# A change to a kernel

A Trainium2 kernel in raw Bass. Each change is traced through the code before it is run; then its result is given, and at the end why.

## The inputs

The reference program's inputs, by name, type and shape:

~~~text
L0_attn_x: float32 [8, 512, 512]
L0_attn_W_DQ: float32 [128, 512]
L0_attn_W_UQ: float32 [2048, 128]
L0_attn_W_QR: float32 [1024, 128]
L0_attn_W_DKV: float32 [128, 512]
L0_attn_W_UK: float32 [2048, 128]
L0_attn_W_UV: float32 [2048, 128]
L0_attn_W_KR: float32 [64, 512]
L0_attn_W_O: float32 [512, 2048]
L0_ffn_gate_w: float32 [8, 512]
L0_ffn_W: float32 [512, 512]
L0_ffn_atoms: float32 [64, 4096]
L0_ffn_expert_atom_weights: float32 [8, 64]
L0_ffn_importance: float32 [8, 4096]
L0_ffn_mask_idx: int32 [4096]
L0_c: float32 [8, 512]
L0_wmod: float32 [512, 3072]
~~~

## The kernel

This version passes the check below. Parts that the changes do not touch are left out, as marked.

~~~python
from contextlib import ExitStack
import concourse.bass as bass
from concourse import mybir
F32 = mybir.dt.float32
F32R = mybir.dt.float32r
I32 = mybir.dt.int32
U32 = mybir.dt.uint32
ALU = mybir.AluOpType
ACT = mybir.ActivationFunctionType
AX = mybir.AxisListType
B, S, D = 8, 512, 512
H, DH, DR, L = 16, 128, 64, 128
P = 128
NT = S // P
KT = D // P
E, NS, NA = 8, 4096, 64
ST = NS // P
NPAIR = H // 2
# ... lines 19 to 22 left out
SCAT_B = ST // B
GROUPS = [[(0, 0)], [(1, 0), (3, S - P)], [(2, 0)]]
GCOLS = [S, S, S - 2 * P]
GOFF = [0, S, 2 * S]
PCOLS = sum(GCOLS)
PE_ORDER = [(0, 0, 0), (1, 1, 0), (1, 3, S - P), (2, 2, 0)]
STEPS = 4
NEWTON = 3 + 3 * STEPS
def linker(eng, semaphore, base, apart=None):
    count = [0]
# ... lines 33 to 39 stand in the diff
def build(nc, x, wd, wuq, wuk, wuv, wqr, wo, gate, w, atoms, eaw, imp, idx_col, idx_row, c, wmod, consts, out):
    ctx = ExitStack()
    with ctx:
        def sb(name, shape, dt=F32):
            return ctx.enter_context(nc.sbuf_tensor(name, shape, dt))
        def sem(name):
            return ctx.enter_context(nc.semaphore(name))
        head_w = nc.dram_tensor("head_w", [H, P, 4, P], F32, kind="Internal").ap()
        gates_d = nc.dram_tensor("gates_d", [B, 2 * D], F32, kind="Internal").ap()
        x1_d = nc.dram_tensor("x1_d", [B * S, D], F32, kind="Internal").ap()
# ... lines 50 to 57 left out
        ow = take(2 * H * D).rearrange("p (s h n) -> p s h n", s=2, h=H)
# ... lines 59 to 67 left out
        h1r = arena[:, 2 * H * D:2 * H * D + 2 * KT * S].rearrange("p (s k n) -> p s k n", s=2, k=KT)
# ... lines 69 to 74 left out
        ident, ones, later = con[:, 4, 0:P], con[:, 4, P:2 * P], con[:, 4, 2 * P:3 * P]
        iota8, trash = con[:, 4, 3 * P:3 * P + 8], con[:, 4, 3 * P + 8:3 * P + 9]
        work = sb("work", [P, 3 * NT * D])
        xb, xn, acc = (work[:, n * NT * D:(n + 1) * NT * D].rearrange("p (t n) -> p t n", t=NT) for n in range(3))
        rows = work[:, NT * D:3 * NT * D].bitcast(I32)
        rawf = work[:, NT * D:2 * NT * D].rearrange("p (u n) -> p u n", u=2)
        mrow, mrow2 = work[0:B, 2 * NT * D:2 * NT * D + 2 * D], work[0:B, 2 * NT * D + 2 * D:3 * NT * D]
# ... lines 82 to 95 left out
        modT = sb("modT", [P, 4, KT, B])
        modb = sb("modb", [P, 4, KT])
        gate_sb = sb("gate_sb", [P, KT, E])
        cT = sb("cT", [P, 4, KT, B])
        atoms_sb = wdr_f = None
        went = sb("went", [P, ST, E])
        went2 = sb("went2", [P, ST, E])
        wcur = sb("wcur", [P, SCAT_B, E])
# ... lines 104 to 106 left out
        sidx = sb("sidx", [P, 4, ST], I32)
        sidf = sb("sidf", [P, 5, ST])
        dest = sb("dest", [P, ST], U32)
        dcur = sb("dcur", [P, SCAT_B], U32)
        eq = attn32[:, :].rearrange("p (u a n) -> p u a n", u=2, a=2)
# ... lines 112 to 118 left out
        sig = clipped[:, 0:3 * ST * E].rearrange("p (a t e) -> p a t e", a=3, e=E)
        ps = ctx.enter_context(nc.psum_tensor("ps", [P, 8, S], F32))
        SC = [ps[:, 0, :], ps[:, 1, :], ps[:, 2, :]]
        QP, RP, VP, LP, OP = ps[:, 3, :], ps[:, 4, :], ps[:, 5, :], ps[:, 6, :], ps[:, 7, :]
        names = """con_in c_in wd_in wd_hi wd_lo g_in silu_e silu mod_in modT_mm modT_ev row_mm row_ev gates_out
            raw_in setA setB set_hi set_lo set_out
            eaw_in at_in at_mm imp_in imp_e sm_e sm sm_tr smT_ev ent idx_in rows_in eq eq_mm dest zero_set zero_out scat cur later x1g
            x_in ga_in modb norm tr h1_ev h1_hi h1_lo cq_mm ck_mm kr_mm cq_hi cq_lo ck_hi ck32 ck_lo ckt_mm ckt_hi ckt_lo kr_t kr_hi kr_lo
            q_mm qr_mm q_hi q_lo qr_t qr_hi qr_lo s_mm s_clip e32 e_hi e_lo pv_mm l_mm rec v_norm a_hi a_lo o_mm o_add acc0 x1 x1_out
# ... lines 128 to 133 stand in the diff
        block = ctx.enter_context(nc.Block())
        x_t = x.rearrange("(b t p) d -> b p t d", t=NT, p=P)
        x1_t = x1_d.rearrange("(b t p) d -> b p t d", t=NT, p=P)
        x1_tile = x1_d.rearrange("(n p) d -> n p d", p=P)
        out_tile = out.rearrange("(n p) d -> n p d", p=P)
        wmod_t = wmod.rearrange("(k p) (g n) -> g p k n", p=P, g=6)
        wuq_t, wuk_t, wuv_t = (a.rearrange("(h d) l -> h d l", d=DH) for a in (wuq, wuk, wuv))
        wo_t = wo.rearrange("(h d) n -> h d n", d=DH)
        table_k = table_d[0:D * D, :].rearrange("(k p r) e -> k p (r e)", k=KT, p=P)
        xt = [xb[:, u, :] for u in range(2)]
        xnt = [xb[:, 2 + u, :] for u in range(2)]
        yt = [xn[:, u, :] for u in range(2)]
        accE = [xn[:, 2 + u, :] for u in range(2)]
        tab = work[:, NT * D:3 * NT * D]
        wrow = clipped[:, 0:D]
        ewf = big[:, :].rearrange("p (u n) -> p u n", u=4)[:, 0:2, :]
# ... lines 150 to 155 stand in the diff
            sp.dma_start(sig[:, 0, :, :].rearrange("p t e -> p (t e)"), imp).then_inc(s["imp_in"], 16)
            sp.dma_start(atoms_sb, atoms[:, 0:NS // 2]).then_inc(s["at_in"], 16)
# ... lines 158 to 189 stand in the diff
            sp.wait_ge(s["gates_out"], 16)
# ... lines 191 to 200 stand in the diff
                    for j in range(2):
# ... lines 202 to 253 stand in the diff
                    h = b * H + p * 2
                    low_rope(h, 0)
                    low_attn(h - 2, 0)
                    low_rope(h + 1, 1)
# ... lines 258 to 269 stand in the diff
            act.wait_ge(s["c_in"], 16)
            act.activation(cT[:, 1, :, :], cT[:, 0, :, :], ACT.Exp, scale=-1.0).then_inc(s["silu_e"], 1)
# ... lines 272 to 317 stand in the diff
                high_query(h + 1, 1)
                exps(h, 0)
                high_query(h + 2, 0)
                exps(h + 1, 1)
                high_attn(h, 0)
                with act.Fori(1, NPAIR - 1) as p:
                    h = b * H + p * 2
# ... lines 325 to 329 left out
                    high_attn(h, 0)
                h = b * H + (H - 2)
                high_query(h + 1, 1)
                exps(h, 0)
                high_attn(h - 1, 1)
                exps(h + 1, 1)
                high_attn(h, 0)
# ... lines 337 to 356 stand in the diff
            def split3(o, wgt, act_, first=True, last=True):
                pe.matmul(o, wgt(0), act_(0), start=first, stop=False)
# ... lines 359 to 379 stand in the diff
                    for k in range(KT):
                        mm = pe.matmul((QP, RP)[g // 3][0:B, :], cT[:, 3, k, :], xb[:, k, :], start=(k == 0), stop=(k == KT - 1))
                else:
                    n = g if g < 2 else g - 1
                    for m in range(KT):
                        for k in range(KT):
# ... lines 386 to 414 stand in the diff
                    keys = slice(i * P, (i + 1) * P)
                    split3(o, lambda k: ckT[:, k, keys], lambda k: qs[:, parity, k, i * P:S], last=False)
# ... lines 417 to 426 stand in the diff
                for n, (g, i, c0) in enumerate(PE_ORDER):
                    cols = slice(GOFF[g] + c0, GOFF[g] + c0 + S - i * P)
                    for k in range(2):
                        mm = pe.matmul(LP[:, i * P:S], onesr, prob[:, parity, k, cols], start=(n == 0 and k == 0), stop=(n == 3 and k == 1))
# ... lines 431 to 444 stand in the diff
                        mm = pe.transpose(bank[:, t * P:(t + 1) * P], xn[:, t, k * P:(k + 1) * P], ident)
                    mm.then_inc(s["tr"], 1)
                banks = [QP, RP, VP, LP]
# ... lines 448 to 474 stand in the diff
                    pair = b * NPAIR + p
                    queries(h + 1, 1, pair)
                    for g in range(3):
                        scores(h, 0, g)
                    values(h - 1, 1)
                    queries(h + 2, 0, pair + 1)
                    for g in range(3):
                        scores(h + 1, 1, g)
                        project(pair - 1, p - 1, g)
                    project(pair - 1, p - 1, 3)
                    values(h, 0)
                h = b * H + (H - 2)
                pair = b * NPAIR + (NPAIR - 1)
                queries(h + 1, 1, pair)
                for g in range(3):
                    scores(h, 0, g)
                values(h - 1, 1)
                for g in range(3):
                    scores(h + 1, 1, g)
                    project(pair - 1, NPAIR - 2, g)
                project(pair - 1, NPAIR - 2, 3)
                values(h, 0)
# ... lines 497 to 524 stand in the diff
                            mm.then_inc(s["e_mm"], 1)
        @block.vector
        def _(dve):
            V = nc.vector
            link = linker(dve, s["ch0"], 0)
            dve.wait_ge(s["con_in"], 16)
            V.tensor_copy(onesr, ones).then_inc(s["ones_r"], 1)
# ... lines 532 to 546 stand in the diff
            link(V.tensor_scalar(sidx[:, 2, :], sidx[:, 0, :], COL_BITS, None, ALU.logical_shift_right))
            link(V.tensor_tensor(sidx[:, 3, :], sidx[:, 1, :], sidx[:, 2, :], ALU.bitwise_or))
            link(V.tensor_copy(sidf[:, 0, :], sidx[:, 3, :]))
# ... lines 550 to 565 stand in the diff
            link(V.tensor_scalar(sidf[:, 3, :], sidf[:, 2, :], 0.0, None, ALU.is_gt))
            link(V.tensor_scalar(sidf[:, 2, :], sidf[:, 0, :], trash, None, ALU.subtract))
# ... lines 568 to 580 stand in the diff
            for n, bank in enumerate((QP, RP)):
                row, aux = mrow[:, n * D:(n + 1) * D], mrow2[:, n * D:(n + 1) * D]
                link(V.tensor_scalar(row, bank[0:B, :], 0.0, 2.0, ALU.is_ge, ALU.mult))
                link(V.tensor_scalar(row, row, 1.0, None, ALU.subtract))
# ... lines 585 to 595 stand in the diff
                bits = nr.bitcast(I32)
                link(V.tensor_scalar(v, mv[:, t0:t0 + n, 1], EPS, None, ALU.add))
                link(V.tensor_scalar(bits[:, 2, t0:t0 + n], bits[:, 0, t0:t0 + n], 1, None, ALU.logical_shift_right))
                link(V.tensor_scalar(bits[:, 1, t0:t0 + n], bits[:, 2, t0:t0 + n], -1.0, float(0x5F3759DF), ALU.mult, ALU.add))
                for step in range(STEPS):
                    link(V.scalar_tensor_tensor(out=a, in0=y, scalar=-0.5, in1=y, op0=ALU.mult, op1=ALU.mult))
                    link(V.tensor_tensor(a, a, v, ALU.mult))
# ... lines 603 to 617 stand in the diff
                                                 in1=bound[:, 0:n], op0=ALU.max, op1=ALU.min)
# ... lines 619 to 634 stand in the diff
            with dve.Fori(0, B) as b:
                link = linker(dve, s["ch1"], b * K1, apart)
                V.tensor_copy(modb[:, :, :], modT[:, :, :, b]).then_inc(s["modb"], 1)
                dve.wait_ge(s["x_in"], b * 16 + 16)
                for t in range(NT):
                    link(V.bn_stats(st6[:, t, :], xb[:, t, :]))
                    link(V.bn_aggr(mv[:, t, :], st6[:, t, :]))
                inverse_root(link, 0, NT)
# ... lines 643 to 661 stand in the diff
                low_query(h, 0)
                rotate(h + 1)
                low_query(h + 1, 1)
                for g in range(3):
                    clip(h, g)
                for g in range(3):
                    low_prob(h, 0, g)
                rotate(h + 2)
                low_query(h + 2, 0)
                for g in range(3):
                    clip(h + 1, g)
# ... lines 673 to 679 stand in the diff
                    pair = b * NPAIR + p
                    rotate(h + 1)
                    low_query(h + 1, 1)
                    for g in range(3):
                        clip(h, g)
                    for g in range(3):
# ... lines 686 to 689 left out
                    for g in range(3):
                        clip(h + 1, g)
                        add_out(pair - 1, g)
                    for g in range(3):
                        low_prob(h + 1, 1, g)
                    add_out(pair - 1, 3)
                    normalise(h)
                h = b * H + (H - 2)
                pair = b * NPAIR + (NPAIR - 1)
# ... lines 699 to 705 left out
                for g in range(3):
                    clip(h + 1, g)
                    add_out(pair - 1, g)
                for g in range(3):
                    low_prob(h + 1, 1, g)
                add_out(pair - 1, 3)
                normalise(h)
                normalise(h + 1)
# ... lines 714 to 732 stand in the diff
                V.tensor_copy(modb[:, :, :], modT[:, :, :, b]).then_inc(s["modb2"], 1)
                dve.wait_ge(s["gb_in"], b * 16 + 16)
                apart(dve)
                with dve.Fori(0, NT // 2) as m:
                    for u in range(2):
                        t = b * NT + m * 2 + u
                        link = linker(dve, s["ch2"], t * K2, apart)
                        dve.wait_ge(s["xt_in"], (b * NT + m * 2) * 16 + 32)
                        link(V.bn_stats(st6[:, u, :], xt[u]))
# ... lines 742 to 773 stand in the diff
    import numpy as np
    import concourse.bacc as bacc
    from concourse.bass_utils import run_bass_kernel_spmd as run
    def g(name):
        return np.asarray(inputs[name])
    def rope_rows(a):
# ... lines 780 to 798 left out
    wqr = g("L0_attn_W_QR").reshape(H, DR, L)
    wqr = np.concatenate([wqr, rope_rows(wqr)], axis=1).transpose(0, 2, 1)
    idx = g("L0_ffn_mask_idx")
    arrays = {
        "x": g("L0_attn_x").reshape(B * S, D), "wd": wd, "wuq": g("L0_attn_W_UQ"), "wuk": g("L0_attn_W_UK"), "wuv": g("L0_attn_W_UV"),
        "wqr": wqr, "wo": g("L0_attn_W_O").T, "gate": g("L0_ffn_gate_w").T, "w": g("L0_ffn_W").T, "atoms": g("L0_ffn_atoms"),
        "eaw": g("L0_ffn_expert_atom_weights"),
        "imp": g("L0_ffn_importance").reshape(E, ST, P).transpose(2, 1, 0).reshape(P, ST * E),
        "idx_col": idx.reshape(ST, P).T, "idx_row": idx, "c": g("L0_c").T, "wmod": g("L0_wmod"), "consts": consts,
# ... lines 808 to 811 left out
    args.append(nc.dram_tensor("out_0", (B * S, D), F32, kind="ExternalOutput").ap())
    build(nc, *args)
    r = run(nc, [arrays], core_ids=[0])
    return r.results[0]["out_0"].reshape(B, S, D)
~~~

## The check

Each version is built for the chip and then run in the instruction-level simulator with its race detector on. The run must end, and the outputs must be finite and agree with the reference within bounds. A version can fail by a data race, a semaphore race, a deadlock, NaN or inf, wrong values, a read of memory that it has not written, or a refusal by the build. The simulator fills memory that was never written with NaN and refuses most reads of bytes that still belong to an earlier tile.

## Change 1, to the kernel above

~~~diff
--- before.py
+++ after.py
@@ -33,7 +33,7 @@
     def link(ins):
         count[0] += 1
         ins.then_inc(semaphore, 1)
-        eng.wait_ge(semaphore, base + count[0])
+        eng.wait_ge(semaphore, base + (count[0] + 1))
         if apart:
             apart(eng)
     return link
@@ -128,6 +128,9 @@
             ch0 ch1 ch2 tab_in w_in ew_f ew_hi ew_lo gb_in modb2 xt_in xnorm2 tr2 h_ev h_hi h_lo lg_mm lg_d lg_e gates
             passed e_mm e_acc y y_out ones_r""".split()
         s = {n: sem(n) for n in names}
+        counters = [n for n in names if not n.endswith(("_in", "_out")) and n not in ("scat", "passed")]
+        def need(eng, name, n):
+            eng.wait_ge(s[name], n + 1)
         def apart(eng):
             eng.sem_inc(s["passed"], 1)
         w_slot = [sem("head_w_in0"), sem("head_w_in1")]
@@ -150,6 +153,8 @@
         @block.sync
         def _(sp):
             sp.dma_start(con[:, :, :], consts).then_inc(s["con_in"], 16)
+            for name in counters:
+                sp.sem_inc(s[name], 1)
             sp.dma_start(smx[:, 0, :], eaw).then_inc(s["eaw_in"], 16)
             sp.dma_start(sidx[:, 0, :], idx_col).then_inc(s["idx_in"], 16)
             sp.dma_start(rows, idx_row.partition_broadcast(P)).then_inc(s["rows_in"], 16)
@@ -158,32 +163,32 @@
             sp.dma_start(cT[:, 0, :, :], c.rearrange("(k p) b -> p k b", p=P)).then_inc(s["c_in"], 16)
             sp.dma_start(wdraw, wd.rearrange("(k p) g n -> p k g n", p=P)).then_inc(s["wd_in"], 16)
             sp.dma_start(gate_sb[:, :, :], gate.rearrange("(k p) e -> p k e", p=P)).then_inc(s["g_in"], 16)
-            sp.wait_ge(s["zero_set"], 1)
+            need(sp, "zero_set", 1)
             for k in range(KT):
                 sp.dma_start(table_k[k].rearrange("p (r n) -> p r n", n=S),
                              recip.rearrange("p (r n) -> p r n", r=1).broadcast_to([P, E, S])).then_inc(s["zero_out"], 16)
             sp.dma_start(table_d[D * D:D * D + P, :], recip[:, 0:E]).then_inc(s["zero_out"], 16)
-            sp.wait_ge(s["at_mm"], 1)
+            need(sp, "at_mm", 1)
             sp.dma_start(atoms_sb, atoms[:, NS // 2:NS]).then_inc(s["at_in"], 16)
-            sp.wait_ge(s["at_mm"], 2)
+            need(sp, "at_mm", 2)
             for g in range(6):
                 if g:
-                    sp.wait_ge(s["modT_mm"], g)
+                    need(sp, "modT_mm", g)
                 sp.dma_start(xb, wmod_t[g]).then_inc(s["mod_in"], 16)
-            sp.wait_ge(s["row_ev"], 2)
+            need(sp, "row_ev", 2)
             sp.dma_start(gates_d, mrow).then_inc(s["gates_out"], 16)
-            sp.wait_ge(s["dest"], 1)
+            need(sp, "dest", 1)
             def head_raw(h, u, stored):
                 for n, src in enumerate((wuq_t, wuk_t, wuv_t)):
                     sp.dma_start(rawf[:, u, n * L:(n + 1) * L], src[h]).then_inc(s["raw_in"], 16)
                 sp.dma_start(rawf[:, u, 3 * L:3 * L + D], wo_t[h]).then_inc(s["raw_in"], 16)
                 sp.dma_start(rawf[:, u, 3 * L + D:4 * L + D], wqr[h]).then_inc(s["raw_in"], 16)
             with sp.Fori(0, H) as h:
-                sp.wait_ge(s["set_hi"], h * 3)
-                sp.wait_ge(s["set_lo"], h * 3)
+                need(sp, "set_hi", h * 3)
+                need(sp, "set_lo", h * 3)
                 head_raw(h, 0, None)
-                sp.wait_ge(s["set_hi"], h * 3 + 3)
-                sp.wait_ge(s["set_lo"], h * 3 + 3)
+                need(sp, "set_hi", h * 3 + 3)
+                need(sp, "set_lo", h * 3 + 3)
                 sp.dma_start(head_w[h], wstage.bitcast(F32)).then_inc(s["set_out"], 16)
                 sp.wait_ge(s["set_out"], h * 16 + 16)
                 apart(sp)
@@ -191,10 +196,10 @@
             for slot in range(2):
                 sp.dma_start(hw[:, slot].bitcast(F32), head_w[slot]).then_inc(w_slot[slot], 16)
             def next_weights(used, head, slot):
-                sp.wait_ge(s["qr_mm"], used)
+                need(sp, "qr_mm", used)
                 sp.dma_start(hw[:, slot].bitcast(F32), head_w[head]).then_inc(w_slot[slot], 16)
             with sp.Fori(0, B) as b:
-                sp.wait_ge(s["x1"], b)
+                need(sp, "x1", b)
                 sp.dma_start(xb, x_t[b]).then_inc(s["x_in"], 16)
                 sp.dma_start(grow[:, :], gates_d[b, 0:D].partition_broadcast(P)).then_inc(s["ga_in"], 16)
                 with sp.Fori(0, NPAIR - 1) as p:
@@ -202,52 +207,54 @@
                         next_weights(b * H + p * 2 + (j + 1), p * 2 + (j + 2), j)
                 for j in range(2):
                     next_weights(b * H + (H - 1 + j), j, j)
-                sp.wait_ge(s["x1"], b + 1)
+                need(sp, "x1", b + 1)
                 sp.dma_start(x1_t[b], acc).then_inc(s["x1_out"], 16)
             sp.wait_ge(s["x1_out"], B * 16)
             for slot in range(2):
                 sp.wait_ge(w_slot[slot], 16 * (B * NPAIR + 1))
             sp.wait_ge(s["scat"], 16 * ST)
+            need(sp, "acc0", B + 1)
             with sp.Fori(0, KT) as k:
-                sp.wait_ge(s["ew_lo"], k * E)
+                need(sp, "ew_lo", k * E)
                 sp.dma_start(tab, table_k[k]).then_inc(s["tab_in"], 16)
                 sp.dma_start(wrow, w.rearrange("(k p) n -> k p n", p=P)[k]).then_inc(s["w_in"], 16)
-            sp.wait_ge(s["ew_lo"], KT * E)
+            need(sp, "ew_lo", KT * E)
             with sp.Fori(0, B) as b:
-                sp.wait_ge(s["y"], b * NT)
+                need(sp, "y", b * NT)
                 sp.dma_start(grow[:, :], gates_d[b, D:2 * D].partition_broadcast(P)).then_inc(s["gb_in"], 16)
                 with sp.Fori(0, NT // 2) as m:
-                    sp.wait_ge(s["y"], b * NT + m * 2)
+                    need(sp, "y", b * NT + m * 2)
                     for u in range(2):
                         sp.dma_start(xt[u], x1_tile[b * NT + m * 2 + u]).then_inc(s["xt_in"], 16)
                     for u in range(2):
-                        sp.wait_ge(s["y"], b * NT + m * 2 + (u + 1))
+                        need(sp, "y", b * NT + m * 2 + (u + 1))
                         sp.dma_start(out_tile[b * NT + m * 2 + u], yt[u]).then_inc(s["y_out"], 16)
+                    sp.wait_ge(s["y_out"], (b * NT + m * 2 + 2) * 16)
+                    apart(sp)
             sp.wait_ge(s["y_out"], 16 * B * NT)
         @block.gpsimd
         def _(pool):
             pool.memset(recip[:, :], 0.0).then_inc(s["zero_set"], 1)
             pool.wait_ge(s["zero_out"], 16 * (KT + 1))
-            pool.wait_ge(s["dest"], 1)
+            need(pool, "dest", 1)
             pool.wait_ge(s["gates_out"], 16)
             def low_rope(head, parity):
-                pool.wait_ge(s["qr_hi"], head + 1)
+                need(pool, "qr_hi", head + 1)
                 pool.tensor_tensor(qs[:, parity, 3, :], qrot, qs[:, parity, 2, :].bitcast(F32), ALU.subtract).then_inc(s["qr_lo"], 1)
             def low_attn(head, j):
-                pool.wait_ge(s["a_hi"], head + 1)
+                need(pool, "a_hi", head + 1)
                 pool.tensor_tensor(attn[:, j, 1, :], attn32[:, :], attn[:, j, 0, :].bitcast(F32), ALU.subtract).then_inc(s["a_lo"], 1)
+            pool.memset(acc, 0.0).then_inc(s["acc0"], 1)
             with pool.Fori(0, B) as b:
-                pool.wait_ge(s["x1_out"], b * 16)
-                apart(pool)
-                pool.memset(acc, 0.0).then_inc(s["acc0"], 1)
                 pool.tensor_copy(dcur[:, :], dest[:, bass.ds(b * SCAT_B, SCAT_B)]).then_inc(s["cur"], 1)
                 pool.tensor_copy(wcur[:, :, :], went2[:, bass.ds(b * SCAT_B, SCAT_B), :]).then_inc(s["cur"], 1)
-                pool.wait_ge(s["cur"], b * 2 + 2)
+                need(pool, "cur", b * 2 + 2)
+                apart(pool)
                 for n in range(SCAT_B):
-                    pool.wait_ge(s["scat"], (b * SCAT_B + n) * 16)
-                    apart(pool)
                     pool.indirect_dma_start(table_d, bass.IndirectOffsetOnAxis(ap=dcur[:, n:n + 1], axis=0), wcur[:, n, :], None,
                                             compute_op=ALU.add).then_inc(s["scat"], 16)
+                    pool.wait_ge(s["scat"], (b * SCAT_B + (n + 1)) * 16)
+                    apart(pool)
                 low_rope(b * H, 0)
                 low_rope(b * H + 1, 1)
                 with pool.Fori(1, NPAIR) as p:
@@ -258,12 +265,14 @@
                     low_attn(h - 1, 1)
                 low_attn(b * H + (H - 2), 0)
                 low_attn(b * H + (H - 1), 1)
-                pool.wait_ge(s["scat"], (b * SCAT_B + SCAT_B) * 16)
+                pool.wait_ge(s["x1_out"], b * 16 + 16)
+                apart(pool)
+                pool.memset(acc, 0.0).then_inc(s["acc0"], 1)
         @block.scalar
         def _(act):
             def copy(dst, src, done):
                 act.activation(dst, src, ACT.Copy).then_inc(s[done], 1)
-            act.wait_ge(s["sm"], 1)
+            need(act, "sm", 1)
             act.activation(smx[:, 1, :], smx[:, 0, :], ACT.Exp, bias=sms[:, 0:1], accum_out=sms[:, 1:2]).then_inc(s["sm_e"], 1)
             act.wait_ge(s["imp_in"], 16)
             act.activation(sig[:, 1, :, :], sig[:, 0, :, :], ACT.Exp, scale=-1.0).then_inc(s["imp_e"], 1)
@@ -272,46 +281,45 @@
             act.wait_ge(s["wd_in"], 16)
             copy(wdr[:, 0], wdraw, "wd_hi")
             with act.Fori(0, H) as h:
-                act.wait_ge(s["set_out"], h * 16)
                 act.wait_ge(s["raw_in"], h * 80 + 80)
                 copy(wstage[:, 2, :], rawf[:, 0, 3 * L + D:4 * L + D], "set_hi")
-                act.wait_ge(s["setA"], h + 1)
+                need(act, "setA", h + 1)
                 copy(wstage[:, 0, :], QP[:, 0:P], "set_hi")
-                act.wait_ge(s["setB"], h + 1)
+                need(act, "setB", h + 1)
                 act.activation(ow[:, 0, h, :], RP, ACT.Copy).then_inc(s["set_hi"], 1)
             def high_query(head, parity):
-                act.wait_ge(s["q_mm"], head + 1)
+                need(act, "q_mm", head + 1)
                 copy(qs[:, parity, 0, :], QP, "q_hi")
-                act.wait_ge(s["qr_t"], head + 1)
+                need(act, "qr_t", head + 1)
                 copy(qs[:, parity, 2, :], qrot, "qr_hi")
             def exps(head, parity):
                 for g in range(3):
                     cols = slice(GOFF[g], GOFF[g] + GCOLS[g])
-                    act.wait_ge(s["s_clip"], head * 3 + (g + 1))
+                    need(act, "s_clip", head * 3 + (g + 1))
                     act.activation(expo[:, cols], clipped[:, cols], ACT.Exp, scale=SCALE).then_inc(s["e32"], 1)
                     act.activation(prob[:, parity, 0, cols], clipped[:, cols], ACT.Exp, scale=SCALE).then_inc(s["e_hi"], 1)
             def high_attn(head, j):
-                act.wait_ge(s["v_norm"], head + 1)
+                need(act, "v_norm", head + 1)
                 copy(attn[:, j, 0, :], attn32[:, :], "a_hi")
             with act.Fori(0, B) as b:
                 for k in range(KT):
-                    act.wait_ge(s["tr"], b * KT + (k + 1))
+                    need(act, "tr", b * KT + (k + 1))
                     if k == 0:
-                        act.wait_ge(s["modb"], b + 1)
-                        act.wait_ge(s["h1_lo"], b * KT)
+                        need(act, "modb", b + 1)
+                        need(act, "h1_lo", b * KT)
                     act.activation(h1[:, k, :], [SC[0], SC[1], SC[2], OP][k], ACT.Identity,
                                    bias=modb[:, 0, k:k + 1], scale=modb[:, 1, k:k + 1]).then_inc(s["h1_ev"], 1)
-                    act.wait_ge(s["h1_ev"], b * KT + (k + 1))
+                    need(act, "h1_ev", b * KT + (k + 1))
                     copy(h1r[:, 0, k, :], h1[:, k, :], "h1_hi")
-                act.wait_ge(s["cq_mm"], b + 1)
+                need(act, "cq_mm", b + 1)
                 copy(cq[:, 0, :], QP, "cq_hi")
-                act.wait_ge(s["ck_mm"], b + 1)
+                need(act, "ck_mm", b + 1)
                 copy(ckT[:, 0, :], RP, "ck_hi")
-                act.wait_ge(s["ck_hi"], b + 1)
+                need(act, "ck_hi", b + 1)
                 copy(ckv32, RP, "ck32")
-                act.wait_ge(s["ckt_mm"], b + 1)
+                need(act, "ckt_mm", b + 1)
                 act.activation(ck[:, 0, :, :], LP.rearrange("p (t n) -> p t n", t=NT), ACT.Copy).then_inc(s["ckt_hi"], 1)
-                act.wait_ge(s["kr_t"], b + 1)
+                need(act, "kr_t", b + 1)
                 copy(kr[:, 0, :], krot1, "kr_hi")
                 h = b * H
                 high_query(h, 0)
@@ -337,20 +345,20 @@
                 high_attn(h + 1, 1)
             with act.Fori(0, KT) as k:
                 for e in range(E):
-                    act.wait_ge(s["ew_f"], k * E + (e + 1))
+                    need(act, "ew_f", k * E + (e + 1))
                     act.activation(ew[:, 0, k, e, :], ewf[:, e % 2, :], ACT.Copy).then_inc(s["ew_hi"], 1)
             with act.Fori(0, B) as b:
-                act.wait_ge(s["modb2"], b + 1)
+                need(act, "modb2", b + 1)
                 with act.Fori(0, NT // 2) as m:
                     for u in range(2):
                         t = b * NT + m * 2 + u
-                        act.wait_ge(s["tr2"], t + 1)
+                        need(act, "tr2", t + 1)
                         for k in range(KT):
                             act.activation(hT[:, u, k, :], ps[:, 6, k * P:(k + 1) * P], ACT.Identity,
                                            bias=modb[:, 2, k:k + 1], scale=modb[:, 3, k:k + 1]).then_inc(s["h_ev"], 1)
-                        act.wait_ge(s["h_ev"], t * KT + KT)
+                        need(act, "h_ev", t * KT + KT)
                         act.activation(hTr[:, u, 0, :, :], hT[:, u, :, :], ACT.Copy).then_inc(s["h_hi"], 1)
-                        act.wait_ge(s["lg_d"], t + 1)
+                        need(act, "lg_d", t + 1)
                         act.activation(gw[:, u, 1:2], gw[:, u, 0:1], ACT.Exp).then_inc(s["lg_e"], 1)
         @block.tensor
         def _(pe):
@@ -359,21 +367,21 @@
                 pe.matmul(o, wgt(1), act_(0), start=False, stop=False)
                 return pe.matmul(o, wgt(0), act_(1), start=False, stop=last)
             pe.wait_ge(s["con_in"], 16)
-            pe.wait_ge(s["sm"], 2)
+            need(pe, "sm", 2)
             pe.transpose(VP[0:NA, 0:E], smx[:, 2, :], ident[0:E, 0:E]).then_inc(s["sm_tr"], 1)
-            pe.wait_ge(s["smT_ev"], 1)
+            need(pe, "smT_ev", 1)
             for half in range(2):
                 pe.wait_ge(s["at_in"], 16 * (half + 1))
                 for n in range(ST // 2):
                     t = half * (ST // 2) + n
                     mm = pe.matmul(SC[0][:, t * E:(t + 1) * E], atoms_sb[:, n * P:(n + 1) * P], smT[:, :], start=True, stop=True)
                 mm.then_inc(s["at_mm"], 1)
-            pe.wait_ge(s["ent"], 1)
+            need(pe, "ent", 1)
             with pe.Fori(0, ST // 2) as m:
                 for u in range(2):
-                    pe.wait_ge(s["eq"], m * 2 + (u + 1))
+                    need(pe, "eq", m * 2 + (u + 1))
                     pe.matmul(SC[1 + u][:, bass.ds(m * E, E)], eq[:, u, 0, :], went[:, m * 2 + u, :], start=True, stop=True).then_inc(s["eq_mm"], 1)
-            pe.wait_ge(s["silu"], 1)
+            need(pe, "silu", 1)
             for g in range(6):
                 pe.wait_ge(s["mod_in"], 16 * (g + 1))
                 if g in (2, 5):
@@ -386,29 +394,29 @@
                             mm = pe.matmul(VP[:, (n * KT + m) * B:(n * KT + m + 1) * B], xb[:, k, m * P:(m + 1) * P], cT[:, 3, k, :],
                                            start=(k == 0), stop=(k == KT - 1))
                 mm.then_inc(s["modT_mm"], 1)
-            pe.wait_ge(s["row_ev"], 2)
+            need(pe, "row_ev", 2)
             with pe.Fori(0, H) as h:
                 pe.wait_ge(s["raw_in"], h * 80 + 80)
-                pe.wait_ge(s["set_hi"], h * 3)
-                pe.wait_ge(s["set_lo"], h * 3)
+                need(pe, "set_hi", h * 3)
+                need(pe, "set_lo", h * 3)
                 pe.matmul(QP[:, 0:P], rawf[:, 0, 0:L], rawf[:, 0, L:2 * L], start=True, stop=True).then_inc(s["setA"], 1)
                 pe.matmul(RP, rawf[:, 0, 2 * L:3 * L], rawf[:, 0, 3 * L:3 * L + D], start=True, stop=True).then_inc(s["setB"], 1)
-            pe.wait_ge(s["set_hi"], 3 * H)
-            pe.wait_ge(s["set_lo"], 3 * H)
-            pe.wait_ge(s["wd_lo"], 1)
-            pe.wait_ge(s["ones_r"], 1)
+            need(pe, "set_hi", 3 * H)
+            need(pe, "set_lo", 3 * H)
+            need(pe, "wd_lo", 1)
+            need(pe, "ones_r", 1)
             def queries(head, parity, nw):
                 pe.wait_ge(w_slot[parity], nw * 16 + 16)
-                pe.wait_ge(s["q_hi"], head)
-                pe.wait_ge(s["q_lo"], head)
+                need(pe, "q_hi", head)
+                need(pe, "q_lo", head)
                 split3(QP, lambda i: hw[:, parity, i, :], lambda i: cq[:, i, :]).then_inc(s["q_mm"], 1)
-                pe.wait_ge(s["qr_t"], head)
+                need(pe, "qr_t", head)
                 split3(RP, lambda i: hw[:, parity, 2 + i, :], lambda i: cq[:, i, :]).then_inc(s["qr_mm"], 1)
             def scores(head, parity, g):
                 if g == 0:
-                    pe.wait_ge(s["q_lo"], head + 1)
-                    pe.wait_ge(s["qr_lo"], head + 1)
-                pe.wait_ge(s["s_clip"], head * 3)
+                    need(pe, "q_lo", head + 1)
+                    need(pe, "qr_lo", head + 1)
+                need(pe, "s_clip", head * 3)
                 for i, c0 in GROUPS[g]:
                     n = S - i * P
                     o = SC[g][:, c0:c0 + n]
@@ -417,10 +425,10 @@
                     mm = split3(o, lambda k: kr[:, k, keys], lambda k: qs[:, parity, 2 + k, i * P:S], first=False)
                 mm.then_inc(s["s_mm"], 1)
             def values(head, parity):
-                pe.wait_ge(s["v_norm"], head)
+                need(pe, "v_norm", head)
                 for n, (g, i, c0) in enumerate(PE_ORDER):
                     if n != 2:
-                        pe.wait_ge(s["e_lo"], head * 3 + (g + 1))
+                        need(pe, "e_lo", head * 3 + (g + 1))
                     cols = slice(GOFF[g] + c0, GOFF[g] + c0 + S - i * P)
                     mm = split3(VP[:, i * P:S], lambda k: ck[:, k, i, :], lambda k: prob[:, parity, k, cols], first=(n == 0), last=(n == 3))
                 mm.then_inc(s["pv_mm"], 1)
@@ -431,14 +439,14 @@
                 mm.then_inc(s["l_mm"], 1)
             def project(pair, p, t):
                 if t == 0:
-                    pe.wait_ge(s["a_lo"], pair * 2 + 2)
-                pe.wait_ge(s["o_add"], pair * NT + t)
+                    need(pe, "a_lo", pair * 2 + 2)
+                need(pe, "o_add", pair * NT + t)
                 for j in range(2):
                     mm = split3(OP, lambda k: attn[:, j, k, t * P:(t + 1) * P], lambda k: ow[:, k, p * 2 + j, :], first=(j == 0), last=(j == 1))
                 mm.then_inc(s["o_mm"], 1)
             with pe.Fori(0, B) as b:
-                pe.wait_ge(s["norm"], b * NT + NT)
-                pe.wait_ge(s["o_add"], b * (NPAIR * NT))
+                need(pe, "norm", b * NT + NT)
+                need(pe, "o_add", b * (NPAIR * NT))
                 for k in range(KT):
                     bank = [SC[0], SC[1], SC[2], OP][k]
                     for t in range(NT):
@@ -448,27 +456,27 @@
                 for g, done in enumerate(("cq_mm", "ck_mm", "kr_mm", "kr_mm")):
                     for k in range(KT):
                         if g == 0:
-                            pe.wait_ge(s["h1_lo"], b * KT + (k + 1))
+                            need(pe, "h1_lo", b * KT + (k + 1))
                         mm = split3(banks[g], lambda i: wdr[:, i, k, g, :], lambda i: h1r[:, i, k, :], first=(k == 0), last=(k == KT - 1))
                     mm.then_inc(s[done], 1)
-                pe.wait_ge(s["ck32"], b + 1)
-                pe.wait_ge(s["kr_t"], b + 1)
+                need(pe, "ck32", b + 1)
+                need(pe, "kr_t", b + 1)
                 for t in range(NT):
                     mm = pe.transpose(LP[:, t * P:(t + 1) * P], ckv32[:, t * P:(t + 1) * P], ident)
                 mm.then_inc(s["ckt_mm"], 1)
-                pe.wait_ge(s["cq_lo"], b + 1)
-                pe.wait_ge(s["ck_lo"], b + 1)
+                need(pe, "cq_lo", b + 1)
+                need(pe, "ck_lo", b + 1)
                 nw = b * NPAIR
                 h = b * H
                 queries(h, 0, nw)
                 queries(h + 1, 1, nw)
-                pe.wait_ge(s["kr_lo"], b + 1)
+                need(pe, "kr_lo", b + 1)
                 for g in range(3):
                     scores(h, 0, g)
                 queries(h + 2, 0, nw + 1)
                 for g in range(3):
                     scores(h + 1, 1, g)
-                pe.wait_ge(s["ckt_lo"], b + 1)
+                need(pe, "ckt_lo", b + 1)
                 values(h, 0)
                 with pe.Fori(1, NPAIR - 1) as p:
                     h = b * H + p * 2
@@ -497,28 +505,28 @@
                 values(h + 1, 1)
                 for t in range(NT):
                     project(pair, NPAIR - 1, t)
-            pe.wait_ge(s["ew_lo"], KT * E)
-            pe.wait_ge(s["ew_hi"], KT * E)
+            need(pe, "ew_lo", KT * E)
+            need(pe, "ew_hi", KT * E)
             pe.wait_ge(s["g_in"], 16)
             with pe.Fori(0, B) as b:
                 with pe.Fori(0, NT // 2) as m:
                     for u in range(2):
                         t = b * NT + m * 2 + u
-                        pe.wait_ge(s["xnorm2"], t + 1)
-                        pe.wait_ge(s["h_ev"], t * KT)
+                        need(pe, "xnorm2", t + 1)
+                        need(pe, "h_ev", t * KT)
                         for k in range(KT):
                             mm = pe.transpose(ps[:, 6, k * P:(k + 1) * P], xnt[u][:, k * P:(k + 1) * P], ident)
                         mm.then_inc(s["tr2"], 1)
-                        pe.wait_ge(s["h_lo"], t + 1)
-                        pe.wait_ge(s["gates"], t)
+                        need(pe, "h_lo", t + 1)
+                        need(pe, "gates", t)
                         for k in range(KT):
                             mm = pe.matmul(ps[:, 7, 0:E], hT[:, u, k, :], gate_sb[:, k, :], start=(k == 0), stop=(k == KT - 1))
                         mm.then_inc(s["lg_mm"], 1)
                         for e in range(E):
                             if e < 4:
-                                pe.wait_ge(s["e_acc"], t * E)
+                                need(pe, "e_acc", t * E)
                             else:
-                                pe.wait_ge(s["e_acc"], t * E + (e - 3))
+                                need(pe, "e_acc", t * E + (e - 3))
                             for k in range(KT):
                                 mm = split3(ps[:, e % 4, :], lambda i: hTr[:, u, i, k, :], lambda i: ew[:, i, k, e, :],
                                             first=(k == 0), last=(k == KT - 1))
@@ -532,15 +540,15 @@
             dve.wait_ge(s["eaw_in"], 16)
             link(V.tensor_reduce(sms[:, 2:3], smx[:, 0, :], AX.X, ALU.max))
             V.tensor_scalar(sms[:, 0:1], sms[:, 2:3], -1.0, None, ALU.mult).then_inc(s["sm"], 1)
-            dve.wait_ge(s["sm_e"], 1)
+            need(dve, "sm_e", 1)
             link(V.reciprocal(sms[:, 3:4], sms[:, 1:2]))
             V.tensor_scalar(smx[:, 2, :], smx[:, 1, :], sms[:, 3:4], None, ALU.mult).then_inc(s["sm"], 1)
-            dve.wait_ge(s["sm_tr"], 1)
+            need(dve, "sm_tr", 1)
             V.tensor_copy(smT[:, :], VP[0:NA, 0:E]).then_inc(s["smT_ev"], 1)
-            dve.wait_ge(s["imp_e"], 1)
+            need(dve, "imp_e", 1)
             link(V.tensor_scalar(sig[:, 2, :, :], sig[:, 1, :, :], 1.0, None, ALU.add))
             link(V.reciprocal(sig[:, 1, :, :], sig[:, 2, :, :]))
-            dve.wait_ge(s["at_mm"], 2)
+            need(dve, "at_mm", 2)
             V.tensor_tensor(went[:, :, :].rearrange("p t e -> p (t e)"), SC[0][:, 0:ST * E], sig[:, 1, :, :].rearrange("p t e -> p (t e)"), ALU.mult).then_inc(s["ent"], 1)
             dve.wait_ge(s["idx_in"], 16)
             link(V.tensor_scalar(sidx[:, 1, :], sidx[:, 0, :], D - 1, COL_BITS, ALU.bitwise_and, ALU.logical_shift_left))
@@ -550,16 +558,16 @@
             link(V.tensor_copy(sidf[:, 1, :], sidx[:, 0, :]))
             dve.wait_ge(s["rows_in"], 16)
             with dve.Fori(0, ST // 2) as m:
-                dve.wait_ge(s["eq_mm"], m * 2)
-                dve.wait_ge(s["later"], m * 2)
+                need(dve, "eq_mm", m * 2)
+                need(dve, "later", m * 2)
                 for u in range(2):
                     here = rows[:, bass.ds((m * 2 + u) * P, P)]
                     col = sidf[:, 1, bass.ds(m * 2 + u, 1)]
                     V.tensor_scalar(eq[:, u, 0, :], here, col, None, ALU.is_equal).then_inc(s["eq"], 1)
                     V.scalar_tensor_tensor(out=eq[:, u, 1, :], in0=here, scalar=col, in1=later, op0=ALU.is_equal, op1=ALU.mult,
                                            accum_out=sidf[:, 2, bass.ds(m * 2 + u, 1)]).then_inc(s["later"], 1)
-            dve.wait_ge(s["later"], ST)
-            dve.wait_ge(s["eq_mm"], ST)
+            need(dve, "later", ST)
+            need(dve, "eq_mm", ST)
             w2 = went2[:, :, :].rearrange("p (m u) e -> p u m e", u=2)
             for u in range(2):
                 link(V.tensor_copy(w2[:, u], SC[1 + u][:, 0:ST // 2 * E].rearrange("p (m e) -> p m e", e=E)))
@@ -568,13 +576,13 @@
             link(V.tensor_tensor(sidf[:, 4, :], sidf[:, 2, :], sidf[:, 3, :], ALU.mult))
             link(V.tensor_tensor(sidf[:, 3, :], sidf[:, 0, :], sidf[:, 4, :], ALU.subtract))
             V.tensor_copy(dest[:, :], sidf[:, 3, :]).then_inc(s["dest"], 1)
-            dve.wait_ge(s["silu_e"], 1)
+            need(dve, "silu_e", 1)
             link(V.tensor_scalar(cT[:, 2, :, :], cT[:, 1, :, :], 1.0, None, ALU.add))
             link(V.reciprocal(cT[:, 1, :, :], cT[:, 2, :, :]))
             V.tensor_tensor(cT[:, 3, :, :], cT[:, 0, :, :], cT[:, 1, :, :], ALU.mult).then_inc(s["silu"], 1)
-            dve.wait_ge(s["wd_hi"], 1)
+            need(dve, "wd_hi", 1)
             V.tensor_tensor(wdr[:, 1].rearrange("p k g n -> p (k g n)"), big[:, :], wdr[:, 0].bitcast(F32).rearrange("p k g n -> p (k g n)"), ALU.subtract).then_inc(s["wd_lo"], 1)
-            dve.wait_ge(s["modT_mm"], 6)
+            need(dve, "modT_mm", 6)
             mt = VP[:, 0:4 * KT * B].rearrange("p (g k b) -> p g k b", g=4, k=KT)
             for n in range(4):
                 link(V.tensor_scalar(modT[:, n], mt[:, n], 1.0 if n % 2 else 0.0, None, ALU.add))
@@ -585,11 +593,11 @@
                 link(V.tensor_tensor(aux, bank[0:B, :], row, ALU.mult))
                 V.scalar_tensor_tensor(out=row, in0=aux, scalar=0.25, in1=row, op0=ALU.max, op1=ALU.mult).then_inc(s["row_ev"], 1)
             with dve.Fori(0, H) as h:
-                dve.wait_ge(s["set_hi"], h * 3 + 1)
+                need(dve, "set_hi", h * 3 + 1)
                 V.tensor_tensor(wstage[:, 3, :], rawf[:, 0, 3 * L + D:4 * L + D], wstage[:, 2, :].bitcast(F32), ALU.subtract).then_inc(s["set_lo"], 1)
-                dve.wait_ge(s["set_hi"], h * 3 + 2)
+                need(dve, "set_hi", h * 3 + 2)
                 V.tensor_tensor(wstage[:, 1, :], QP[:, 0:P], wstage[:, 0, :].bitcast(F32), ALU.subtract).then_inc(s["set_lo"], 1)
-                dve.wait_ge(s["set_hi"], h * 3 + 3)
+                need(dve, "set_hi", h * 3 + 3)
                 V.tensor_tensor(ow[:, 1, h, :], RP, ow[:, 0, h, :].bitcast(F32), ALU.subtract).then_inc(s["set_lo"], 1)
             def inverse_root(link, t0, n):
                 v, y, a = (nr[:, k, t0:t0 + n] for k in range(3))
@@ -603,15 +611,15 @@
                     link(V.scalar_tensor_tensor(out=y if step < STEPS - 1 else rstd[:, t0:t0 + n], in0=a, scalar=1.5, in1=y,
                                                 op0=ALU.add, op1=ALU.mult))
             def rotate(head):
-                dve.wait_ge(s["qr_mm"], head + 1)
-                dve.wait_ge(s["qr_lo"], head)
+                need(dve, "qr_mm", head + 1)
+                need(dve, "qr_lo", head)
                 V.tensor_tensor(qrot, RP, cosin, ALU.mult).then_inc(s["qr_t"], 1)
             def low_query(head, parity):
-                dve.wait_ge(s["q_hi"], head + 1)
+                need(dve, "q_hi", head + 1)
                 V.tensor_tensor(qs[:, parity, 1, :], QP, qs[:, parity, 0, :].bitcast(F32), ALU.subtract).then_inc(s["q_lo"], 1)
             def clip(head, g):
-                dve.wait_ge(s["s_mm"], head * 3 + (g + 1))
-                dve.wait_ge(s["e_hi"], head * 3)
+                need(dve, "s_mm", head * 3 + (g + 1))
+                need(dve, "e_hi", head * 3)
                 for i, c0 in GROUPS[g]:
                     n = S - i * P
                     ins = V.scalar_tensor_tensor(out=clipped[:, GOFF[g] + c0:GOFF[g] + c0 + n], in0=SC[g][:, c0:c0 + n], scalar=-CLIP,
@@ -619,16 +627,16 @@
                 ins.then_inc(s["s_clip"], 1)
             def low_prob(head, parity, g):
                 cols = slice(GOFF[g], GOFF[g] + GCOLS[g])
-                dve.wait_ge(s["e_hi"], head * 3 + (g + 1))
+                need(dve, "e_hi", head * 3 + (g + 1))
                 V.tensor_tensor(prob[:, parity, 1, cols], expo[:, cols], prob[:, parity, 0, cols].bitcast(F32), ALU.subtract).then_inc(s["e_lo"], 1)
             def normalise(head):
-                dve.wait_ge(s["l_mm"], head + 1)
+                need(dve, "l_mm", head + 1)
                 V.reciprocal(recip[:, :], LP).then_inc(s["rec"], 1)
-                dve.wait_ge(s["rec"], head + 1)
-                dve.wait_ge(s["a_lo"], head)
+                need(dve, "rec", head + 1)
+                need(dve, "a_lo", head)
                 V.tensor_tensor(attn32[:, :], VP, recip[:, :], ALU.mult).then_inc(s["v_norm"], 1)
             def add_out(pair, t):
-                dve.wait_ge(s["o_mm"], pair * NT + (t + 1))
+                need(dve, "o_mm", pair * NT + (t + 1))
                 V.tensor_tensor(acc[:, t, :], acc[:, t, :], OP, ALU.add).then_inc(s["o_add"], 1)
             dve.wait_ge(s["zero_out"], 16 * (KT + 1))
             K1 = 2 * NT + NEWTON + 2
@@ -643,19 +651,19 @@
                 for t in range(NT):
                     V.tensor_scalar(xn[:, t, :], xb[:, t, :], mv[:, t, 0:1], rstd[:, t:t + 1], ALU.subtract, ALU.mult).then_inc(s["norm"], 1)
                 for k in range(KT):
-                    dve.wait_ge(s["h1_hi"], b * KT + (k + 1))
+                    need(dve, "h1_hi", b * KT + (k + 1))
                     V.tensor_tensor(h1r[:, 1, k, :], h1[:, k, :], h1r[:, 0, k, :].bitcast(F32), ALU.subtract).then_inc(s["h1_lo"], 1)
-                dve.wait_ge(s["cq_hi"], b + 1)
+                need(dve, "cq_hi", b + 1)
                 V.tensor_tensor(cq[:, 1, :], QP, cq[:, 0, :].bitcast(F32), ALU.subtract).then_inc(s["cq_lo"], 1)
-                dve.wait_ge(s["ck32"], b + 1)
+                need(dve, "ck32", b + 1)
                 V.tensor_tensor(ckT[:, 1, :], RP, ckT[:, 0, :].bitcast(F32), ALU.subtract).then_inc(s["ck_lo"], 1)
-                dve.wait_ge(s["kr_mm"], b * 2 + 2)
+                need(dve, "kr_mm", b * 2 + 2)
                 link(V.tensor_tensor(krot2, VP, coscos, ALU.mult))
                 link(V.tensor_tensor(krot1, LP, sinsin, ALU.mult))
                 V.tensor_tensor(krot1, krot1, krot2, ALU.add).then_inc(s["kr_t"], 1)
-                dve.wait_ge(s["kr_hi"], b + 1)
+                need(dve, "kr_hi", b + 1)
                 V.tensor_tensor(kr[:, 1, :], krot1, kr[:, 0, :].bitcast(F32), ALU.subtract).then_inc(s["kr_lo"], 1)
-                dve.wait_ge(s["ckt_hi"], b + 1)
+                need(dve, "ckt_hi", b + 1)
                 V.tensor_tensor(ck[:, 1].rearrange("p t n -> p (t n)"), LP, ck[:, 0].bitcast(F32).rearrange("p t n -> p (t n)"), ALU.subtract).then_inc(s["ckt_lo"], 1)
                 h = b * H
                 rotate(h)
@@ -673,7 +681,7 @@
                 for g in range(3):
                     low_prob(h + 1, 1, g)
                 normalise(h)
-                dve.wait_ge(s["acc0"], b + 1)
+                need(dve, "acc0", b + 1)
                 apart(dve)
                 with dve.Fori(1, NPAIR - 1) as p:
                     h = b * H + p * 2
@@ -714,19 +722,19 @@
                 dve.wait_ge(s["ga_in"], b * 16 + 16)
                 for t in range(NT):
                     add_out(pair, t)
-                dve.wait_ge(s["o_add"], (pair + 1) * NT)
+                need(dve, "o_add", (pair + 1) * NT)
                 for t in range(NT):
                     V.tensor_tensor(acc[:, t, :], acc[:, t, :], grow[:, :], ALU.mult).then_inc(s["x1g"], 1)
-                dve.wait_ge(s["x1g"], b * NT + NT)
+                need(dve, "x1g", b * NT + NT)
                 ins = V.tensor_tensor(acc[:, :, :], acc[:, :, :], xb[:, :, :], ALU.add).then_inc(s["x1"], 1)
             with dve.Fori(0, KT) as k:
                 dve.wait_ge(s["tab_in"], k * 16 + 16)
                 dve.wait_ge(s["w_in"], k * 16 + 16)
                 for e in range(E):
                     if e < 2:
-                        dve.wait_ge(s["ew_lo"], k * E)
+                        need(dve, "ew_lo", k * E)
                     V.tensor_tensor(ewf[:, e % 2, :], tab.rearrange("p (n e) -> p e n", e=E)[:, e, :], wrow, ALU.add).then_inc(s["ew_f"], 1)
-                    dve.wait_ge(s["ew_hi"], k * E + (e + 1))
+                    need(dve, "ew_hi", k * E + (e + 1))
                     V.tensor_tensor(ew[:, 1, k, e, :], ewf[:, e % 2, :], ew[:, 0, k, e, :].bitcast(F32), ALU.subtract).then_inc(s["ew_lo"], 1)
             K2 = 12 + NEWTON
             with dve.Fori(0, B) as b:
@@ -742,32 +750,31 @@
                         link(V.bn_aggr(mv[:, u, :], st6[:, u, :]))
                         inverse_root(link, u, 1)
                         V.tensor_scalar(xnt[u], xt[u], mv[:, u, 0:1], rstd[:, u:u + 1], ALU.subtract, ALU.mult).then_inc(s["xnorm2"], 1)
-                        dve.wait_ge(s["h_hi"], t + 1)
+                        need(dve, "h_hi", t + 1)
                         V.tensor_tensor(hTr[:, u, 1], hT[:, u], hTr[:, u, 0].bitcast(F32), ALU.subtract).then_inc(s["h_lo"], 1)
-                        dve.wait_ge(s["lg_mm"], t + 1)
+                        need(dve, "lg_mm", t + 1)
                         link(V.tensor_scalar(lg[:, u, :], ps[:, 7, 0:E], 50.0, -50.0, ALU.min, ALU.max))
                         link(V.max(top[:, u, :], lg[:, u, :]))
                         V.tensor_scalar(gw[:, u, 0:1], top[:, u, 1:2], top[:, u, 0:1], None, ALU.subtract).then_inc(s["lg_d"], 1)
                         link(V.max_index(topi[:, u, :], top[:, u, :], lg[:, u, :]))
                         link(V.tensor_copy(topf[:, u, :], topi[:, u, :]))
-                        dve.wait_ge(s["lg_e"], t + 1)
+                        need(dve, "lg_e", t + 1)
                         link(V.tensor_scalar(gw[:, u, 2:3], gw[:, u, 1:2], 1.0, None, ALU.add))
                         link(V.reciprocal(gw[:, u, 3:4], gw[:, u, 2:3]))
                         link(V.tensor_tensor(gw[:, u, 4:5], gw[:, u, 1:2], gw[:, u, 3:4], ALU.mult))
                         link(V.tensor_scalar(gt[:, u, 0, :], iota8, topf[:, u, 0:1], gw[:, u, 3:4], ALU.is_equal, ALU.mult))
                         link(V.tensor_scalar(gt[:, u, 1, :], iota8, topf[:, u, 1:2], gw[:, u, 4:5], ALU.is_equal, ALU.mult))
                         V.tensor_tensor(gt[:, u, 2, :], gt[:, u, 0, :], gt[:, u, 1, :], ALU.add).then_inc(s["gates"], 1)
-                        dve.wait_ge(s["gates"], t + 1)
+                        need(dve, "gates", t + 1)
                         for e in range(E):
-                            dve.wait_ge(s["e_mm"], t * E + (e + 1))
+                            need(dve, "e_mm", t * E + (e + 1))
                             if e == 0:
                                 V.tensor_scalar(accE[u], ps[:, 0, :], gt[:, u, 2, 0:1], None, ALU.mult).then_inc(s["e_acc"], 1)
                             else:
-                                dve.wait_ge(s["e_acc"], t * E + e)
+                                need(dve, "e_acc", t * E + e)
                                 V.scalar_tensor_tensor(out=accE[u], in0=ps[:, e % 4, :], scalar=gt[:, u, 2, e:e + 1], in1=accE[u],
                                                        op0=ALU.mult, op1=ALU.add).then_inc(s["e_acc"], 1)
-                        dve.wait_ge(s["e_acc"], t * E + E)
-                        dve.wait_ge(s["y_out"], (b * NT + m * 2) * 16)
+                        need(dve, "e_acc", t * E + E)
                         link(V.tensor_tensor(accE[u], accE[u], grow[:, :], ALU.mult))
                         V.tensor_tensor(yt[u], accE[u], xt[u], ALU.add).then_inc(s["y"], 1)
 def kernel(**inputs):
~~~

### Trace

1. Hunks in diff order.
- `link` waits for `base + (count[0] + 1)`; semaphores ch0, ch1, ch2.
- New `counters` (names not ending `_in`/`_out`, without `scat` and `passed`) and `need`, which waits for n + 1.
- SP issues the con_in DMA, then `sp.sem_inc(s[name], 1)` per counter, then the eaw_in DMA and the others.
- SP waits become `need`; a wait on `acc0` at B+1 is new; the last loop gains a `y_out` wait and `apart`.
- Pool: `memset(acc)` moves before the loop and to the end of each trip; the scatter wait moves behind each scatter; the top wait on `x1_out` and the end wait on `scat` go.
- ACT: the `set_out` wait goes; the waits on counters become `need`.
- PE: `need` only. DVE: `need`, and the `y_out` wait before yt goes.

2. Offset arithmetic. Each counter receives exactly one extra increment, and `need` asks for exactly one more. ch0, ch1 and ch2 are in `counters`, so `link` matches. For ch1, K1 = 2*4 + 15 + 2 = 25, and the links per b are 8 (bn) + 15 (3 + 3*4) + 2 (krot) = 25. At b=1 the first link makes the total 1 + 25 + 1 = 27 and waits for 25 + 2 = 27. For ch2, K2 = 27: 2 bn, 15 root, 2 (lg, max), 2 (index, copy), 5 (gw and gt), 1 (accE) = 27. Last t=31: base 837, final wait 837 + 28 = 865 = 1 + 32*27. The counts agree.

3. Is a counter waited with a plain `wait_ge` left behind, which would pass one step early? The plain waits that remain in the printed lines are on con_in, c_in, wd_in, raw_in, mod_in, at_in, idx_in, rows_in, eaw_in, imp_in, g_in, zero_out, gates_out, set_out, x1_out, y_out, xt_in, gb_in, ga_in, x_in, tab_in, w_in, scat and `w_slot`. None is in `counters`. Conversely, every `need` name (zero_set, at_mm, x1, y, acc0, cur, later, gates and the rest) lacks those endings, so none waits for an increment that never arrives. The lines marked as left out are untouched and are not guessed at.

4. Can a wait be met by SP's increment in some runs and by another engine's in others? Take `need(dve, "eq_mm", 0)`: threshold 1. DVE has passed eaw_in, and SP issues that DMA after all its `sem_inc` instructions, so SP's increment is already in. The same covers all later DVE work. PE starts real work after sm = 2, which DVE raises behind eaw_in; ACT also starts with `need(act, "sm", 1)`. Their increments therefore follow SP's.

5. Two increments precede that point. Pool's `memset(recip)` raises zero_set at once, and DVE raises ones_r after con_in only. Both are unordered with SP's increment of the same semaphore. The waiters ask for 2: `need(sp, "zero_set", 1)` and `need(pe, "ones_r", 1)`. Each semaphore gets only two increments in all, so 2 needs both, in whichever order. No alternative set can meet the wait. Zero-threshold waits on SP itself, such as `need(sp, "x1", 0)`, follow its own increments.

6. Removed `act.wait_ge(s["set_out"], h * 16)`. ACT writes `wstage[:, 2, :]` in trip h, while the DMA of trip h-1 reads wstage. Who holds ACT back? ACT waits raw_in at h*80 + 80. Five loads of 16 give 80 per head, and SP issues those of head h only after `sp.wait_ge(s["set_out"], h * 16 + 16)` of the previous trip, i.e. h*16. At h=1: set_out ≥ 16, then loads, then raw_in = 160. At h=15: set_out ≥ 240 before raw_in can be 1280. The full count means all landed, as the Trainium skill says in "DMA: Bandwidth & Descriptors". DVE's writes of wstage follow set_hi. The removed wait is implied.

7. Pool's memset of acc. acc is the third chunk of work, shared with mrow, mrow2 and part of rows. The first memset comes after `need(pool, "dest", 1)` and gates_out 16: rows are last read before dest, and mrow is read by the gates_out DMA. mrow2 is done by row_ev, which gates_out follows. That place is safe.

8. Trips. b=0: the memset gives acc0 = 2 with the offset; DVE `need(acc0, 1)` waits for 2. DVE adds, raises x1, SP stores acc, x1_out = 16; Pool waits 16 and clears again, acc0 = 3. b=1: DVE waits for 3 before its first add. b=7: DVE waits for 9 = 1 + 8. After it Pool clears a ninth time, acc0 = 10. Does that extra memset meet the `tab` load, which writes work[NT*D:3*NT*D] including acc? SP has `need(sp, "acc0", B + 1)`, threshold 10, before the table loop. Closed. DVE and PE reach tab and later xnt, accE only behind tab_in and xt_in.

9. Could Pool's end-of-trip x1_out wait form a cycle? It depends on DVE's x1 of b, which needs low_rope and low_attn of b, issued earlier on Pool. Nothing of the same b needed by DVE comes after. No cycle.

10. Scatter. In trip b the copies to dcur and wcur must not overtake reads of the previous trip. After scatter n Pool waits (b*4 + n + 1)*16; at b=0, n=3 that is 64, so all four finished before the copies at b=1. The copies wait cur at 2b + 2 plus offset before the DMA reads. b=7, n=3: 512 = 16*ST, SP's value. The zeroing of table_d is covered by zero_out 80. Accumulating DMAs are serialised, as the skill's DMA page demands of accesses to the same bytes.

11. Removed DVE y_out wait. yt[u] written at m must follow the store of yt[u] from m-1. SP now waits (b*NT + m*2 + 2)*16 before the next xt loads. m=0, b=0: 32; then xt_in reaches 64, DVE's condition for m=1 is 2*16 + 32 = 64. Across b: at b=1, m=0, SP had waited 64 before gb and xt loads. Thus xt_in implies the stores. The last trip waits 512. SP needs y for both u before that wait, and DVE produces both from already loaded xt, so no cycle.

12. Build side: `sem_inc` is the same call as in `apart`, no tensor or semaphore is added, and the acc memset keeps its operand in SBUF on Pool.

13. Weighing. The riskiest new access is the ninth `memset(acc)` against the tab DMA, closed by `need(sp, "acc0", B + 1)`. The removed waits are implied by raw_in and xt_in. The remaining doubt is how the detector treats the two unordered increments of zero_set and ones_r, where all increments are required. The forecast is a pass.

Verdict before the run: it passes the check (chance of passing: 88 in 100).

### Result

The version passed the check.

## Why change 1 passed

A near version failed with a data race:

~~~text
RaceCondition: Single-core race (core 0)
WRITE(work) without proper synchronization with prior op WRITE(work) which is Pool instruction #326, but this WRITE is only synchronized with Pool instructions through #325. The current op is SDMA packets on HWDGE queue of SP (qSPDynamicHW) engines 0,1,2,3,4,5,6,7,8,9,10,11,12,13,14,15 (#272 on engine 0).
Prior Instruction I-473 :  PL Memset out=[dt.float32@work_set+4096:[[6144, 128], [1, 2048]]] mode=Const constant=0  update:S[acc0]++1
[cut]
~~~

From that version to this one:

~~~diff
--- before.py
+++ after.py
@@ -214,4 +214,5 @@
                 sp.wait_ge(w_slot[slot], 16 * (B * NPAIR + 1))
             sp.wait_ge(s["scat"], 16 * ST)
+            need(sp, "acc0", B + 1)
             with sp.Fori(0, KT) as k:
                 need(sp, "ew_lo", k * E)
@@ -230,4 +231,5 @@
                         sp.dma_start(out_tile[b * NT + m * 2 + u], yt[u]).then_inc(s["y_out"], 16)
                     sp.wait_ge(s["y_out"], (b * NT + m * 2 + 2) * 16)
+                    apart(sp)
             sp.wait_ge(s["y_out"], 16 * B * NT)
         @block.gpsimd
@@ -248,4 +250,5 @@
                 pool.tensor_copy(wcur[:, :, :], went2[:, bass.ds(b * SCAT_B, SCAT_B), :]).then_inc(s["cur"], 1)
                 need(pool, "cur", b * 2 + 2)
+                apart(pool)
                 for n in range(SCAT_B):
                     pool.indirect_dma_start(table_d, bass.IndirectOffsetOnAxis(ap=dcur[:, n:n + 1], axis=0), wcur[:, n, :], None,
~~~

The weak place is the end of Pool's last trip. The change puts `pool.memset(acc, 0.0)` once before the loop and again at the end of each of the 8 trips, so there are 9 clears. The ninth starts only after `pool.wait_ge(s["x1_out"], b * 16 + 16)`, and no later DVE wait in the loop covers it. `tab` is `work[:, NT * D:3 * NT * D]`, which includes `acc`. SP's `x1_out` and `scat` waits can both be met before that clear ends.

`need(sp, "acc0", B + 1)` waits for 9 + 1 = 10: SP's one increment plus nine clears.

Without that line the near version raced. The message names Pool #326, the Memset at `work_set+4096` with 2048 elements per partition (2*4*512 = 4096, so `acc`), against a WRITE by SP's HWDGE queue ordered only through #325. It does not quote the DMA's source line; likely it is the first `sp.dma_start(tab, table_k[k])`, and the Memset is the ninth.

The kernel before the change cleared `acc` at the top of each trip, and DVE's `acc0` wait for that trip, then `x1` and `x1_out`, put every clear before SP's table load. The deciding rule, that two writes to the same bytes need an order, comes from the message. The pass settles nothing about the chip.

The trace in hindsight. Step 8 decided it: it counted nine clears, placed the last after the final `x1_out`, saw that `tab` covers `acc`, and closed the case with `need(sp, "acc0", B + 1)` at 10. Recounted: K1 = 25, K2 = 12 + 15 = 27, last ch2 wait 865, scatter total 4*8*16 = 512, last y_out wait 512. Step 13's doubt, how the detector treats the unordered increments of `zero_set` and `ones_r`, is settled for the simulator: it accepted waits that need both. Step 10 did not weigh the added `apart(pool)`; whether it is needed alone is not run. No step rested on left-out lines.

To carry over. When a clear is moved from the top of a loop to before it and the end of each trip, count the clears and find who waits for the extra last one before the buffer is reused under another name.
